# A change to a kernel

A Trainium2 kernel in Tile for eight cores. Each change is traced through the code before it is run; then its result is given, and at the end why.

## The inputs

From the reference program:

~~~python
kernel_name = 'mk_decoder_preln_d1_seqx_r4_2f26c4'
~~~

The reference program's inputs, by name, type and shape, before any split over the cores:

~~~text
x: bfloat16 [1, 2048, 256]
ctx_1024: bfloat16 [1, 1601, 256]
L0_attn_W_qkv: bfloat16 [256, 768]
L0_attn_b_qkv: bfloat16 [768]
L0_attn_ln_w: bfloat16 [256]
L0_attn_ln_b: bfloat16 [256]
L0_xattn_Wq: bfloat16 [256, 256]
L0_xattn_bq: bfloat16 [256]
L0_xattn_Wk: bfloat16 [256, 256]
L0_xattn_bk: bfloat16 [256]
L0_xattn_Wv: bfloat16 [256, 256]
L0_xattn_bv: bfloat16 [256]
L0_xattn_Wo: bfloat16 [256, 256]
L0_xattn_bo: bfloat16 [256]
L0_ffn_Wq: bfloat16 [256, 256]
L0_ffn_bq: bfloat16 [256]
L0_ffn_Wk: bfloat16 [256, 256]
L0_ffn_bk: bfloat16 [256]
L0_ffn_Wv: bfloat16 [256, 256]
L0_ffn_bv: bfloat16 [256]
L0_ffn_Wo: bfloat16 [256, 256]
L0_ffn_bo: bfloat16 [256]
L0_ffn_router_w: bfloat16 [256, 1]
L0_ffn_router_b: bfloat16 [1]
L0_ffn_W1: bfloat16 [4, 256, 1024]
L0_ffn_b1: bfloat16 [4, 1024]
L0_ffn_W2: bfloat16 [4, 1024, 256]
L0_ffn_b2: bfloat16 [4, 256]
L0_ffn_ln1_g: bfloat16 [256]
L0_ffn_ln1_b: bfloat16 [256]
L0_ffn_ln2_g: bfloat16 [256]
L0_ffn_ln2_b: bfloat16 [256]
~~~

## The kernel

This version passes the check below.

~~~python
from contextlib import ExitStack
import ml_dtypes
import numpy as np
import concourse.bass as bass
from concourse import mybir
from concourse.expressions import smin
BF = mybir.dt.bfloat16
F32 = mybir.dt.float32
I32 = mybir.dt.int32
A = mybir.AluOpType
AX = mybir.AxisListType
AF = mybir.ActivationFunctionType
ET = mybir.EngineType
GROUP = [list(range(8))]
EPS = 1e-5
KV = 4 * 128 + 16 * 17
def input_shard_spec():
    return {}
class Background:
    HOLD = -1
    def __init__(self):
        self.tasks = []
        self.now = 0
        self.held = None
    def add(self, gen, first=False):
        self.tasks.insert(0 if first else len(self.tasks), [gen, self.now])
    def one(self, force=False):
        for t in [self.held] if self.held else list(self.tasks):
            while force or t[1] <= self.now:
                try:
                    d = next(t[0])
                except StopIteration:
                    self.tasks.remove(t)
                    break
                self.held = t if d == self.HOLD else None
                t[1] = self.now + max(d or 0, 0)
                return True
        return False
    def tick(self):
        self.now += 1
    def drain(self):
        while self.tasks:
            if not self.one():
                self.tick()
class CountPE:
    def __init__(self, eng):
        self.eng = eng
        self.cols = [0]
        self.ns = [0]
    def matmul(self, out, lhsT, rhs, **kw):
        n = int(np.prod(rhs.shape[1:]))
        self.cols[0] += n * lhsT.shape[0] // 128
        self.ns[0] += n / 1.95 + (0 if lhsT.shape[0] == 128 else 150)
        return self.eng.matmul(out, lhsT, rhs, **kw)
    def transpose(self, out, in_, ident):
        self.ns[0] += 66
        return self.eng.transpose(out, in_, ident)
def kernel(tc, ins, outs):
    nc = tc.nc
    out = outs[0][:, :, :]
    w = {k: v[tuple(slice(None) for _ in v.shape)] for k, v in ins.items()}
    V, S, G, T = nc.vector, nc.scalar, nc.gpsimd, CountPE(nc.tensor)
    def const_bf(name, arr):
        return nc.inline_tensor(np.ascontiguousarray(arr.astype(ml_dtypes.bfloat16)), name=name)
    ident_d = const_bf("c_ident", np.eye(128, dtype=np.float32))
    pp, cc_ = np.arange(128)[:, None], np.arange(192)[None]
    mB = ((cc_ - pp >= 0) & (cc_ - pp < 64)) / 128.0
    mask_d = const_bf("c_mask", mB)
    mA = np.zeros((8, 64, 64))
    mA[1:] = ((np.arange(64)[None] - np.arange(64)[:, None] + 64) < 64) / 128.0
    maskh_d = const_bf("c_maskh", mA.reshape(512, 64))
    okrow = np.ones((8, 128), np.float32)
    okrow[4, :63] = 0
    okrow_d = nc.inline_tensor(okrow, name="c_okrow")
    with ExitStack() as es:
        cst = es.enter_context(tc.sbuf_pool(name="cst", bufs=1))
        wk = es.enter_context(tc.sbuf_pool(name="wk", bufs=2))
        tmp = es.enter_context(tc.sbuf_pool(name="tmp", bufs=4))
        ptp = es.enter_context(tc.sbuf_pool(name="ptp", bufs=4))
        def C(name, shape, dt=BF):
            return cst.tile(shape, dt, name=name)
        prelude = ExitStack()
        prelude.enter_context(tc.manual_schedule(engines={ET.PE, ET.Activation, ET.DVE, ET.Pool}))
        pre = prelude.enter_context(tc.psum_pool(name="pre", bufs=8))
        def early(shape=(128, 512), dt=F32):
            return pre.tile(list(shape), dt, name="p")
        def big():
            return pss.tile([128, 3, 512], F32, name="s")
        def misc(shape=(128, 512), dt=F32):
            return (post[0].tile(list(shape), dt, name="p") if post else psm.tile(list(shape), dt, name="m"))
        post = []
        pid = nc.sync.partition_id()
        zz = C("zz", [128, 512])
        V.memset(zz[:], 0.0)
        ident = C("ident", [128, 128])
        nc.scalar.dma_start(out=ident[:], in_=ident_d[:])
        Wqkv = C("Wqkv", [128, 2, 768])
        nc.scalar.dma_start(out=Wqkv[:, 0], in_=w["L0_attn_W_qkv"][0:128, :])
        S.preload_act_table(AF.Exp)
        xo = C("xo", [128, 2, 256])
        xh = C("xh", [64, 256])
        nc.sync.dma_start(out=xo[:], in_=w["x"][0, bass.ds(pid * 256, 256), :].rearrange("(t p) c -> p t c", p=128))
        nc.sync.dma_start(out=Wqkv[:, 1], in_=w["L0_attn_W_qkv"][128:256, :])
        nc.sync.dma_start(out=xh[:], in_=w["x"][0, bass.ds((pid * 256 + 1984) % 2048, 64), :])
        ctx = C("ctx", [128, 2, 256])
        nc.sync.dma_start(out=ctx[:, 0], in_=w["ctx_1024"][0, bass.ds(pid * 128, 128), :])
        nc.sync.dma_start(out=ctx[:, 1], in_=w["ctx_1024"][0, bass.ds(smin(pid * 128 + 1024, 1473), 128), :])
        Wx = C("Wx", [128, 4, 2, 256])
        def loadw(eng, dst, n):
            eng.dma_start(out=dst, in_=w[n].rearrange("(c p) o -> p c o", p=128))
        loadw(nc.scalar, Wx[:, 1], "L0_xattn_Wk")
        loadw(nc.scalar, Wx[:, 2], "L0_xattn_Wv")
        waug = C("waug", [2, 768])
        nc.sync.dma_start(out=waug[1:2], in_=w["L0_attn_b_qkv"].rearrange("(o c) -> o c", o=1))
        maskh = C("maskh", [64, 64])
        nc.sync.dma_start(out=maskh[:], in_=maskh_d[bass.ds(pid * 64, 64), :])
        okv = C("okv", [128, 1], F32)
        nc.sync.dma_start(out=okv[:], in_=okrow_d[bass.ds(pid, 1), :].rearrange("o p -> p o"))
        brow = C("brow", [16, 128])
        frow = C("frow", [64, 128])
        V.memset(brow[:], 0.0)
        for i, n in enumerate(["L0_xattn_bq", "L0_xattn_bk", "L0_ffn_bq", "L0_ffn_bk"]):
            nc.gpsimd.dma_start(
                out=brow[4 * i : 4 * i + 4].rearrange("g (j d) -> g j d", d=32)[:, :, 0:16],
                in_=w[n].rearrange("(g j d) -> g j d", j=4, d=16),
            )
        mask = C("mask", [128, 192])
        nc.sync.dma_start(out=mask[:], in_=mask_d[:])
        loadw(nc.sync, Wx[:, 0], "L0_xattn_Wq")
        nc.sync.dma_start(out=frow[0:32], in_=w["L0_ffn_b1"].rearrange("e (f p) -> (e f) p", p=128))
        nc.sync.dma_start(out=frow[32:34], in_=w["L0_xattn_bv"].rearrange("(c p) -> c p", p=128))
        nc.sync.dma_start(out=frow[34:36], in_=w["L0_ffn_bv"].rearrange("(c p) -> c p", p=128))
        bc = {}
        def load_bc(eng, n):
            bc[n] = C("bc_" + n, [128, 256])
            eng.dma_start(out=bc[n][:], in_=w[n].partition_broadcast(128))
        load_bc(nc.sync, "L0_attn_ln_b")
        load_bc(nc.sync, "L0_attn_ln_w")
        loadw(nc.sync, Wx[:, 3], "L0_xattn_Wo")
        Wf = C("Wf", [128, 4, 2, 256])
        for i, n in enumerate(["Wq", "Wk", "Wv", "Wo"]):
            loadw(nc.sync, Wf[:, i], "L0_ffn_" + n)
        bo = C("bo", [1, 2, 256])
        nc.sync.dma_start(out=bo[:, 0], in_=w["L0_xattn_bo"].rearrange("(o c) -> o c", o=1))
        nc.sync.dma_start(out=bo[:, 1], in_=w["L0_ffn_bo"].rearrange("(o c) -> o c", o=1))
        b2 = C("b2", [1, 4, 256])
        cb = C("cb", [128, 4, 256])
        V.memset(cb[:], 0.0)
        for n in ["L0_ffn_ln1_g", "L0_ffn_ln1_b", "L0_ffn_ln2_g", "L0_ffn_ln2_b"]:
            load_bc(nc.sync, n)
        rw = C("rw", [128, 256])
        nc.sync.dma_start(out=rw[:], in_=w["L0_ffn_router_w"].rearrange("c o -> (c o)").partition_broadcast(128))
        rb = C("rb", [128, 1])
        nc.sync.dma_start(out=rb[:], in_=w["L0_ffn_router_b"].partition_broadcast(128))
        nc.sync.dma_start(out=b2[:], in_=w["L0_ffn_b2"].rearrange("(o e) c -> o e c", o=1))
        W1 = C("W1", [128, 4, 2, 1024])
        W2 = C("W2", [128, 4, 8, 256])
        onesc = C("onesc", [128, 1])
        V.memset(onesc[:], 1.0)
        mhalf = C("mhalf", [128, 4], F32)
        G.memset(mhalf[:], -0.5)
        phalf = C("phalf", [128, 4], F32)
        G.memset(phalf[:], 0.5)
        wxq = C("wxq", [128, 2, 512])
        wxk = C("wxk", [128, 2, 512])
        wfq = C("wfq", [128, 2, 512])
        wfk = C("wfk", [128, 2, 512])
        V.memset(wxq[:], 0.0)
        V.memset(wxk[:], 0.0)
        kvx = C("kvx", [128, 16, KV])
        kvf = C("kvf", [128, 16, KV])
        mine = C("mine", [128, 4, KV])
        for i in (0, 2, 3):
            V.memset(mine[:, i, 512:KV].rearrange("p (h d) -> p h d", d=17)[:, :, 16:17], 1.0)
        ones2 = C("ones2", [128, 128])
        ob = C("ob", [128, 2, 256])
        QZ = C("QZ", [128, 2, 4, 4, 128])
        for t_ in (wfq, wfk, ob, ones2):
            V.memset(t_[:], 0.0)
        V.memset(ones2[0:1], 1.0)
        V.memset(ones2[32:33], 1.0)
        def powr(dst, src, n, half):
            G.tensor_tensor(dst, src, half[0 : dst.shape[0], 0:n], A.pow)
        def stats(xin, nm, extra_var=None):
            st = wk.tile([128, 6], F32, name="st" + nm)
            V.bn_stats(st[:], xin)
            mv = wk.tile([128, 2], F32, name="mv" + nm)
            V.bn_aggr(mv[:], st[:])
            ve = wk.tile([128, 1], F32, name="ve" + nm)
            if extra_var is None:
                V.tensor_scalar_add(ve[:], mv[:, 1:2], EPS)
            else:
                V.scalar_tensor_tensor(ve[:], extra_var, EPS, mv[:, 1:2], A.mult, A.add)
            rs = wk.tile([128, 1], F32, name="rs" + nm)
            powr(rs[:], ve[:], 1, mhalf)
            return mv[:, 0:1], rs[:]
        def layernorm(xin, dst, nm):
            m, r = stats(xin, nm)
            V.tensor_scalar(dst, xin, m, r, A.subtract, A.mult)
        def affine_ln(xin, dst, nm, gamma, resid, extra_var=None):
            m, r = stats(xin, nm, extra_var)
            d_ = tmp.tile([128, 256], F32, name="aln", tag="tmp")
            V.scalar_tensor_tensor(d_[:], xin, m, gamma, A.subtract, A.mult)
            V.scalar_tensor_tensor(dst, d_[:], r, resid, A.mult, A.add)
        def transpose2(src, dst, copy=None, alloc=misc):
            p = alloc((128, 2, 128), BF)
            for c in range(2):
                T.transpose(p[:, c], src[:, c * 128 : c * 128 + 128], ident[:])
            (copy or V.tensor_copy)(dst, p[:])
        spare = early()
        collective = ExitStack()
        first_kv = collective.enter_context(tc.collective(replica_groups=GROUP, shared_outs=[kvx[:]], sems=2))
        def send_kv(i):
            first_kv.remote_dma_broadcast_einops(kvx[:, 8 * i : 8 * i + 8], mine[:, i], remote_sem=first_kv.sems[i], repeat="R p f -> S p R f")
        def keep_warm(n):
            for _ in range(n):
                T.matmul(spare[:, 0:256], zz[:, 0:128], zz[:, 0:256], start=True, stop=True)
        keep_warm(17)
        xT = C("xT", [128, 2, 320])
        ptA = [early((128, 192), BF) for _ in range(2)]
        for c in range(2):
            cs = slice(c * 128, c * 128 + 128)
            T.transpose(ptA[c][:, 64:192], xo[:, 0, cs], ident[:])
            T.transpose(ptA[c][:, 0:64], xh[:, cs], ident[0:64, 0:64])
        for c in range(2):
            S.copy(xT[:, c, 0:192], ptA[c][:])
        for a, b in ((0, 512), (512, 768)):
            pcs = early()
            for c in range(2):
                T.matmul(pcs[0:1, 0 : b - a], onesc[:], Wqkv[:, c, a:b], start=c == 0, stop=c == 1)
            S.mul(waug[0:1, a:b], pcs[0:1, 0 : b - a], -1.0)
        ptB = early((128, 2, 128), BF)
        for c in range(2):
            T.transpose(ptB[:, c], xo[:, 1, c * 128 : c * 128 + 128], ident[:])
        S.copy(xT[:, :, 192:320], ptB[:])
        mv0 = C("mv0", [128, 3, 2], F32)
        V.memset(mv0[:, 0], 1.0)
        st0 = C("st0", [128, 3, 6], F32)
        ve0 = C("ve0", [128, 3], F32)
        sd0 = C("sd0", [128, 3], F32)
        rv0 = C("rv0", [128, 3], F32)
        ms = C("ms", [128, 3, 2])
        aug = C("aug", [2, 320])
        def row_std(a, b):
            V.tensor_scalar_add(ve0[:, a:b], mv0[:, a:b, 1], EPS)
            powr(sd0[:, a:b], ve0[:, a:b], b - a, phalf)
        def row_cols(a, b):
            V.tensor_copy(ms[:, a:b, 0], mv0[:, a:b, 0])
            V.reciprocal(rv0[:, a:b], ve0[:, a:b])
            V.tensor_copy(ms[:, a:b, 1], sd0[:, a:b])
        V.bn_stats(st0[:, 1], xo[:, 0])
        V.bn_stats(st0[0:64, 0], xh[:])
        V.bn_aggr(mv0[:, 1], st0[:, 1])
        V.bn_aggr(mv0[0:64, 0], st0[0:64, 0])
        row_std(0, 2)
        V.bn_stats(st0[:, 2], xo[:, 1])
        V.bn_aggr(mv0[:, 2], st0[:, 2])
        row_cols(0, 2)
        row_std(2, 3)
        woT = C("woT", [128, 2, 256])
        wvT = C("wvT", [128, 2, 256])
        def transpose_w(i, dst, pad, alloc=early, copy=None):
            p = alloc((128, 2, 256), BF)
            for ic in range(2):
                for oc in range(2):
                    T.transpose(p[:, ic, oc * 128 : oc * 128 + 128], Wx[:, i, oc, ic * 128 : ic * 128 + 128], ident[:])
            if pad:
                (copy or S.copy)(dst[:].rearrange("p c (h d) -> p c h d", d=32)[:, :, :, 0:16], p[:].rearrange("p c (h d) -> p c h d", d=16))
            else:
                (copy or S.copy)(dst[:], p[:])
        def k_fill(i, srcT, wk_, bcols, alloc, on_act):
            p = alloc()
            for g in range(4):
                for c in range(2):
                    T.matmul(p[:, g * 128 : g * 128 + 128], wk_[:, c, g * 128 : g * 128 + 128], srcT[:, c], start=c == 0, stop=c == 1)
            if on_act:
                for g in range(4):
                    gs = slice(g * 128, g * 128 + 128)
                    S.activation(mine[:, i, gs], p[:, gs], AF.Identity, bias=bcol[:, bcols + g : bcols + g + 1])
            else:
                dst = mine[:, i, 0:512].rearrange("p (g q) -> p g q", g=4)
                V.tensor_tensor(dst, p[:].rearrange("p (g q) -> p g q", g=4), bcast(bcols), A.add)
        def v_fill(i, srcT, wv_, alloc, on_act, ok=None):
            p = alloc()
            for c in range(2):
                T.matmul(p[:, 0:256], srcT[:, c], wv_[:, c], start=c == 0, stop=c == 1)
            dst = mine[:, i, 512:KV].rearrange("p (h d) -> p h d", d=17)[:, :, 0:16]
            p3 = p[:, 0:256].rearrange("p (h d) -> p h d", d=16)
            if ok is not None:
                S.activation(dst, p3, AF.Copy, scale=ok)
            elif on_act:
                S.copy(dst, p3)
            else:
                V.tensor_copy(dst, p3)
        def bcast(bcols):
            return bcol[:, bcols : bcols + 4].rearrange("p (g o) -> p g o", o=1).to_broadcast([128, 4, 128])
        stg = wk.tile([128, 1920], F32, name="stg", tag="x8")
        qT = stg[:, 0:512].rearrange("p (c t q) -> p c t q", c=2, t=2)
        kT = stg[:, 512:1152].rearrange("p (c q) -> p c q", c=2)
        v0 = stg[:, 1152:1920].rearrange("p (t c) -> p t c", t=3)
        sT = C("sT", [128, 2, 192], F32)
        TOK = ((0, 64), (64, 192), (192, 320))
        def proj_mm(dst, wof, a, b, step, first, last):
            n = b - a
            for o in range(2):
                ws = slice(wof + o * 128, wof + o * 128 + 128)
                l, r = (Wqkv[:, step, ws], xT[:, step, a:b]) if step < 2 else (waug[:, ws], aug[:, a:b])
                T.matmul(dst[:, o * n : o * n + n], l, r, start=first and o == 0, stop=last, skip_group_check=True)
        def v_mm(dst, t, steps):
            a, b = TOK[t]
            for c in steps:
                l, r = (xT[:, c, a:b], Wqkv[:, c, 512:768]) if c < 2 else (aug[:, a:b], waug[:, 512:768])
                T.matmul(dst[0 : b - a, 0:256], l, r, start=c == 0, stop=c == 2, skip_group_check=True)
        def two(p, n):
            return p[:, 0 : 2 * n].rearrange("p (o q) -> p o q", o=2)
        pqa, pka = early(), early()
        for c in range(2):
            proj_mm(pqa, 0, 64, 192, c, c == 0, False)
            proj_mm(pka, 256, 0, 192, c, c == 0, False)
        pva = [early(), early()]
        v_mm(pva[1], 1, (0, 1))
        paug = early()
        for t in (1, 0):
            n = TOK[t][1] - TOK[t][0]
            T.matmul(paug[0:2, slice(*TOK[t])], ms[0:n, t], ident[0:n, 0:n], start=True, stop=True)
        S.copy(aug[:, 0:192], paug[0:2, 0:192])
        v_mm(pva[0], 0, (0, 1))
        transpose_w(1, wxk, True)
        pb = early((128, 16), BF)
        T.transpose(pb[:], brow[:], ident[0:16, 0:16])
        bcol = C("bcol", [128, 16], F32)
        S.copy(bcol[:], pb[:])
        proj_mm(pqa, 0, 64, 192, 2, False, True)
        proj_mm(pka, 256, 0, 192, 2, False, True)
        V.tensor_copy(qT[:, :, 0], two(pqa, 128))
        S.copy(kT[:, :, 0:192], two(pka, 192))
        v_mm(pva[1], 1, (2,))
        v_mm(pva[0], 0, (2,))
        V.tensor_scalar(v0[:, 1], pva[1][:, 0:256], rv0[:, 1:2], None, A.mult)
        V.tensor_scalar(v0[0:64, 0], pva[0][0:64, 0:256], rv0[0:64, 0:1], None, A.mult)
        row_cols(2, 3)
        pc = early((128, 2, 256), BF)
        for c in range(2):
            for t in range(2):
                T.transpose(pc[:, t, c * 128 : c * 128 + 128], ctx[:, t, c * 128 : c * 128 + 128], ident[:])
        cT = C("cT", [128, 2, 2, 128])
        S.copy(cT[:].rearrange("p t c q -> p t (c q)"), pc[:])
        transpose_w(2, wvT, False)
        paug = early()
        T.matmul(paug[0:2, 0:128], ms[:, 2], ident[:], start=True, stop=True)
        S.copy(aug[:, 192:320], paug[0:2, 0:128])
        psc = early()
        for c in range(2):
            T.matmul(psc[:, 0:128], kT[:, c, 64:192], qT[:, c, 0], start=c == 0, stop=c == 1)
        for c in range(2):
            T.matmul(psc[0:64, 128:192], kT[:, c, 0:64], qT[:, c, 0, 0:64], start=c == 0, stop=c == 1)
        V.tensor_tensor(sT[:, 0, 0:128], psc[:, 0:128], mask[:, 0:128], A.mult)
        V.tensor_tensor(sT[0:64, 0, 128:192], psc[0:64, 128:192], maskh[:], A.mult)
        k_fill(0, cT[:, 0], wxk, 4, early, True)
        v_fill(0, cT[:, 0], wvT, early, True)
        po = early()[:, 0:256]
        T.matmul(po, sT[:, 0, 0:128], v0[:, 1], start=True, stop=False, skip_group_check=True)
        T.matmul(po[0:64], sT[0:64, 0, 128:192], v0[0:64, 0], start=False, stop=True, skip_group_check=True)
        pqb, pkb, pvb = early(), early(), early()
        for c in range(3):
            proj_mm(pqb, 0, 192, 320, c, c == 0, c == 2)
            proj_mm(pkb, 256, 192, 320, c, c == 0, c == 2)
        v_mm(pvb, 2, (0, 1, 2))
        S.copy(qT[:, :, 1], two(pqb, 128))
        S.copy(kT[:, :, 192:320], two(pkb, 128))
        S.activation(v0[:, 2], pvb[:, 0:256], AF.Copy, scale=rv0[:, 2:3])
        S.copy(mine[:, 1, 512:KV].rearrange("p (h d) -> p h d", d=17)[:, :, 16], okv[:].to_broadcast([128, 16]))
        k_fill(1, cT[:, 1], wxk, 4, early, True)
        v_fill(1, cT[:, 1], wvT, early, True, okv[:])
        waits = []
        def exchange(*pairs):
            with tc.collective(replica_groups=GROUP, shared_outs=[d for d, _ in pairs], sems=len(pairs)) as cc:
                for i, (dst, m_) in enumerate(pairs):
                    cc.remote_dma_broadcast_einops(dst, m_, remote_sem=cc.sems[i], repeat="R p f -> S p R f")
                    waits.append(lambda i=i, dst=dst, cc=cc: cc.wait_inc(cc.sems[i], 16, acquire=[dst]))
        def arrive():
            while waits:
                waits.pop(0)()
        transpose_w(0, wxq, True)
        xb = C("xb", [128, 2, 256], F32)
        for t in range(2):
            G.tensor_tensor(xb[:, t], xo[:, t], bc["L0_attn_ln_b"][:], A.add)
        send_kv(0)
        x1 = C("x1", [128, 2, 256], F32)
        hT = C("hT", [128, 2, 2, 128])
        QTx = C("QTx", [128, 4, 256])
        QTf = C("QTf", [128, 4, 256])
        def q_fill(src, wq, bcols, dst, t, alloc=misc):
            split = alloc is early
            parts = ((2, 3), (0, 1)) if split else ((0, 1, 2, 3),)
            for gs in parts:
                p = alloc()
                for i, g in enumerate(gs):
                    for c in range(2):
                        T.matmul(p[:, i * 128 : i * 128 + 128], wq[:, c, g * 128 : g * 128 + 128], src[:, c], start=c == 0, stop=c == 1)
                if split and gs[0] == 2:
                    for i, g in enumerate(gs):
                        S.activation(dst[:, g, t * 128 : t * 128 + 128], p[:, i * 128 : i * 128 + 128], AF.Identity, bias=bcol[:, bcols + g : bcols + g + 1])
                else:
                    n = len(gs)
                    bias = bcol[:, bcols : bcols + n].rearrange("p (g o) -> p g o", o=1).to_broadcast([128, n, 128])
                    V.tensor_tensor(dst[:, 0:n, t * 128 : t * 128 + 128], p[:, 0 : n * 128].rearrange("p (g q) -> p g q", g=n), bias, A.add)
        affine_ln(po, x1[:, 0], "o", bc["L0_attn_ln_w"][:], xb[:, 0], extra_var=ve0[:, 1:2])
        h0 = wk.tile([128, 256], BF, name="h")
        layernorm(x1[:, 0], h0[:], "1")
        send_kv(1)
        psb = early()
        for c in range(2):
            T.matmul(psb[:, 0:128], kT[:, c, 192:320], qT[:, c, 1], start=c == 0, stop=c == 1)
        for c in range(2):
            T.matmul(psb[:, 128:192], kT[:, c, 64:192], qT[:, c, 1, 0:64], start=c == 0, stop=c == 1)
        keep_warm(6)
        transpose2(h0, hT[:, 0], V.tensor_copy, early)
        keep_warm(1)
        q_fill(hT[:, 0], wxq, 0, QTx, 0, early)
        V.tensor_tensor(sT[:, 1], psb[:, 0:192], mask[:], A.mult)
        V.memset(QZ[:, 0].rearrange("p b c d -> p (b c d)"), 0.0)
        keep_warm(3)
        for i in range(2):
            first_kv.wait_inc(first_kv.sems[i], 16, acquire=[kvx[:, 8 * i : 8 * i + 8]])
        collective.close()
        for c in range(2):
            G.tensor_copy(wfk[:, c].rearrange("p (h d) -> p h d", d=32)[:, :, 0:16], Wf[:, 1, c].rearrange("p (h d) -> p h d", d=16))
            G.tensor_copy(wfq[:, c].rearrange("p (h d) -> p h d", d=32)[:, :, 0:16], Wf[:, 0, c].rearrange("p (h d) -> p h d", d=16))
        for e in range(4):
            V.tensor_copy(W1[0:1, e, 0, 0:1], kvx[0:1, 12, 0:1])
            V.tensor_copy(W2[0:1, e, 0, 0:1], kvx[0:1, 12, 0:1])
        for e in range(4):
            nc.sync.dma_start(out=W1[:, e], in_=w["L0_ffn_W1"][e].rearrange("(c p) f -> p c f", p=128))
            nc.sync.dma_start(out=W2[:, e], in_=w["L0_ffn_W2"][e].rearrange("(f p) o -> p f o", p=128))
        prelude.close()
        es.enter_context(tc.manual_schedule(engines={ET.PE, ET.Activation}))
        stream = ExitStack()
        pss = stream.enter_context(tc.psum_pool(name="pss", bufs=2))
        psm = stream.enter_context(tc.psum_pool(name="psm", bufs=1))
        psa = stream.enter_context(tc.psum_pool(name="psa", bufs=1))
        def out_bias(Wo, bcols, i):
            p = misc()
            for c in range(2):
                T.matmul(p[0:1, 0:256], bvc[:, bcols + c : bcols + c + 1], Wo[:, c], start=c == 0, stop=False)
            T.matmul(p[0:1, 0:256], onesc[0:1], bo[:, i], start=False, stop=True)
            V.tensor_copy(ob[0:1, i], p[0:1, 0:256])
            V.tensor_tensor(ob[32:33, i], p[0:1, 0:256], ob[0:1, i], A.subtract)
        x2 = C("x2", [128, 2, 256], F32)
        src = C("src", [128, 2, 256], F32)
        srcT = C("srcT", [128, 2, 2, 128])
        eo = C("eo", [128, 2, 8, 257])
        bg = Background()
        b1c = C("b1c", [128, 36])
        bvc = b1c[:, 32:36]
        nb1 = C("nb1", [128, 32], F32)
        ready = set(("x", k) for k in range(13))
        HOLD = Background.HOLD
        def weights_prep():
            G.memset(QZ[:, 1].rearrange("p b c d -> p (b c d)"), 0.0)
            yield 6
            p = misc((128, 36), BF)
            T.transpose(p, frow[0:36], ident[0:36, 0:36])
            V.tensor_copy(b1c[:], p[:])
            V.tensor_scalar(nb1[:], p[:, 0:32], -1.0, None, A.mult)
            yield 1
            transpose_w(3, woT, False, misc, V.tensor_copy)
            yield 1
            out_bias(woT, 0, 0)
            yield 1
            out_bias(Wf[:, 3], 2, 1)
            yield 3
            for e in range(4):
                p = misc()
                T.matmul(p[0:1, 0:256], onesc[0:1], b2[0:1, e], start=True, stop=False)
                for f in range(8):
                    T.matmul(p[0:1, 0:256], b1c[:, e * 8 + f : e * 8 + f + 1], W2[:, e, f], start=False, stop=f == 7)
                    if f in (2, 5):
                        yield HOLD
                V.tensor_copy(cb[0:1, e], p[0:1, 0:256])
                V.tensor_tensor(cb[32:33, e], p[0:1, 0:256], cb[0:1, e], A.subtract)
                yield 1
        def stage1_b():
            yield 1
            p = misc()
            T.matmul(p[:, 0:256], sT[:, 1, 0:128], v0[:, 2], start=True, stop=False, skip_group_check=True)
            T.matmul(p[0:64, 0:256], sT[:, 1, 128:192], v0[:, 1], start=False, stop=True, skip_group_check=True)
            po1 = tmp.tile([128, 256], F32, name="po1", tag="tmp")
            V.tensor_copy(po1[:], p[:, 0:256])
            affine_ln(po1[:], x1[:, 1], "o", bc["L0_attn_ln_w"][:], xb[:, 1], extra_var=ve0[:, 2:3])
            h = wk.tile([128, 256], BF, name="h")
            layernorm(x1[:, 1], h[:], "1")
            yield 5
            transpose2(h, hT[:, 1])
            yield 1
            q_fill(hT[:, 1], wxq, 0, QTx, 1)
            ready.add("q1")
            pad_q(QTx, "x", 1)
            yield 1
        LO, HI = 1e-20, 1e20
        cnt = C("cnt", [128, 4], F32)
        def attn_norm(acc, chk=None):
            a3 = acc[:, 0:272].rearrange("p (h d) -> p h d", d=17)
            rec = wk.tile([128, 16, 1], F32, name="rec")
            V.reciprocal(rec[:], a3[:, :, 16:17])
            an = wk.tile([128, 256], BF, name="an")
            V.tensor_tensor(an[:].rearrange("p (h d) -> p h d", d=16), a3[:, :, 0:16], rec[:].to_broadcast([128, 16, 16]), A.mult)
            if chk is not None:
                ok = wk.tile([128, 16], F32, name="ok")
                V.tensor_single_scalar(ok[:], rec[:, :, 0], LO, A.is_ge)
                V.scalar_tensor_tensor(ok[:], rec[:, :, 0], HI, ok[:], A.is_le, A.mult, accum_out=cnt[:, chk : chk + 1])
                checked.add(chk)
            return an
        checked = set()
        def out_proj(aT, Wo, i):
            p = misc()
            for c in range(2):
                T.matmul(p[:, 0:256], aT[:, c], Wo[:, c], start=c == 0, stop=False)
            T.matmul(p[:, 0:256], ones2[:], ob[:, i], start=False, stop=True)
            return p[:, 0:256]
        def cross_tail(t, an):
            yield 1
            aT = wk.tile([128, 2, 128], BF, name="aT")
            transpose2(an, aT[:])
            yield 1
            p = out_proj(aT, woT, 0)
            V.tensor_tensor(x2[:, t], p, x1[:, t], A.add)
            m, r = stats(x2[:, t], "2")
            sb = wk.tile([128, 256], BF, name="sb")
            V.tensor_scalar(sb[:], x2[:, t], m, r, A.subtract, A.mult)
            yield 3
            transpose2(sb, srcT[:, t])
            V.tensor_scalar(src[:, t], x2[:, t], m, r, A.subtract, A.mult)
            yield 1
            k_fill(2 + t, srcT[:, t], wfk, 12, misc, False)
            yield
            v_fill(2 + t, srcT[:, t], Wf[:, 2], misc, False)
            exchange((kvf[:, 8 * t : 8 * t + 8], mine[:, 2 + t]))
            yield 1
            q_fill(srcT[:, t], wfq, 8, QTf, t)
            arrive()
            pad_q(QTf, "f", t)
            ready.add("f%d" % t)
            ready.update(("f", 8 * t + k) for k in range(8))
            yield
        def ffn_tail(t, an, final=False):
            yield 1
            aT = wk.tile([128, 2, 128], BF, name="aT")
            transpose2(an, aT[:])
            yield 1
            p = out_proj(aT, Wf[:, 3], 1)
            z = tmp.tile([128, 256], F32, name="z", tag="tmp")
            V.tensor_tensor(z[:], p, src[:, t], A.add)
            y = wk.tile([128, 256], F32, name="y")
            affine_ln(z[:], y[:], "3", bc["L0_ffn_ln1_g"][:], bc["L0_ffn_ln1_b"][:])
            yb = wk.tile([128, 256], BF, name="yb")
            V.tensor_copy(yb[:], y[:])
            yield 9 if post else 3
            yT = wk.tile([128, 2, 128], BF, name="yT")
            transpose2(yb, yT[:])
            yield 0 if post else 1
            hF = wk.tile([128, 4, 8, 128], BF, name="hF", tag="x8")
            items = [(e, f) for e in range(4) for f in range(8)]
            for i0 in range(0, 32, 4):
                p = misc()
                e, f0 = items[i0]
                for i in range(4):
                    for c in range(2):
                        T.matmul(p[:, i * 128 : i * 128 + 128], W1[:, e, c, (f0 + i) * 128 : (f0 + i) * 128 + 128], yT[:, c], start=c == 0, stop=c == 1)
                bias = nb1[:, i0 : i0 + 4].rearrange("p (f o) -> p f o", o=1).to_broadcast([128, 4, 128])
                V.tensor_tensor(hF[:, e, f0 : f0 + 4], p[:].rearrange("p (f q) -> p f q", f=4), bias, A.max)
                if i0 == 4:
                    ky = wk.tile([128, 1], F32, name="ky")
                    yy = tmp.tile([128, 256], F32, name="yy", tag="tmp")
                    V.scalar_tensor_tensor(yy[:], y[:], 1.0, rw[:], A.mult, A.mult, accum_out=ky[:])
                    V.tensor_tensor(ky[:], ky[:], rb[:], A.add)
                    ki = wk.tile([128, 1], I32, name="ki")
                    V.tensor_copy(ki[:], ky[:])
                    kf = wk.tile([128, 1], F32, name="kf")
                    V.tensor_copy(kf[:], ki[:])
                    gt = wk.tile([128, 1], F32, name="gt")
                    V.tensor_tensor(gt[:], kf[:], ky[:], A.is_gt)
                    V.tensor_tensor(kf[:], kf[:], gt[:], A.subtract)
                    V.tensor_copy(ki[:], kf[:])
                    V.tensor_single_scalar(ki[:], ki[:], 3, A.bitwise_and)
                    V.tensor_copy(kf[:], ki[:])
                    mk = wk.tile([128, 4], F32, name="mk")
                    for e_ in range(4):
                        V.tensor_single_scalar(mk[:, e_ : e_ + 1], kf[:], float(e_), A.is_equal)
                yield
            for e in range(4):
                p = misc()
                T.matmul(p[:, 0:256], ones2[:], cb[:, e], start=True, stop=False)
                for f in range(8):
                    T.matmul(p[:, 0:256], hF[:, e, f], W2[:, e, f], start=False, stop=f == 7)
                    if f == 3 and not post:
                        yield HOLD
                V.scalar_tensor_tensor(y[:], p[:, 0:256], mk[:, e : e + 1], y[:], A.mult, A.add)
                yield
            x2b = tmp.tile([128, 256], F32, name="x2b", tag="tmp")
            V.tensor_tensor(x2b[:], x2[:, t], bc["L0_ffn_ln2_b"][:], A.add)
            o = wk.tile([128, 257], BF, name="o")
            affine_ln(y[:], o[:, 0:256], "4", bc["L0_ffn_ln2_g"][:], x2b[:])
            while len(checked) < 4:
                yield 1
            if not final:
                nok = wk.tile([128, 1], F32, name="nok")
                V.tensor_reduce(nok[:], cnt[:], AX.X, A.add)
                V.tensor_scalar(o[:, 256:257], nok[:], -1.0, 64.0, A.mult, A.add)
            exchange((eo[:, t], o[:]))
            arrive()
            nc.sync.dma_start(out=out[0].rearrange("(r t p) c -> p t r c", r=8, t=2)[:, t], in_=eo[:, t, :, 0:256])
            if t == 0 and not final:
                tot = wk.tile([128, 1], F32, name="tot")
                V.tensor_reduce(tot[:], eo[:, 0, :, 256], AX.X, A.add)
                totb = wk.tile([128, 1], BF, name="totb")
                V.tensor_copy(totb[:], tot[:])
                p = misc()
                T.matmul(p[0:1, 0:1], totb[:], onesc[:], start=True, stop=True)
                V.tensor_copy(unsafe[:], p[0:1, 0:1])
            yield
        unsafe = C("unsafe", [1, 1], I32)
        XS = (QTx, kvx, "x")
        FS = (QTf, kvf, "f")
        segs = [
            (XS, 0, range(13), cross_tail, None),
            (XS, 1, range(13), cross_tail, None),
            (FS, 0, range(8), None, None),
            (FS, 1, range(1), None, None),
            (FS, 0, range(8, 16), ffn_tail, 2),
            (FS, 1, range(1, 16), ffn_tail, 3),
        ]
        banks = [(si, k, j) for si, g in enumerate(segs) for k in g[2] for j in range(4)]
        left = [len(g[2]) * 4 for g in segs]
        accs, kept = {}, {}
        pending = []
        bg.add(weights_prep())
        padded = set()
        def pad_q(src, nm, t):
            for j in range(4):
                r = slice(32 * j, 32 * j + 32)
                G.tensor_copy(QZ[r, t, j], src[r, :, t * 128 : t * 128 + 128])
            padded.add((nm, t))
        pad_q(QTx, "x", 0)
        bg.add(stage1_b())
        def emit_pv():
            while pending:
                si, k, j, pt, b = pending[0]
                (_, kv, _), t, _, after, start = segs[si]
                if si not in accs:
                    acc = psa.tile([128, 512], F32, name="acc")
                    if start is not None:
                        for i in range(2):
                            T.matmul(acc[:, 0:272], ident[:], kept[start][:, i], start=i == 0, stop=False, skip_group_check=True)
                    first = start is None
                    accs[si] = acc
                    open_acc[:] = [acc]
                else:
                    first = False
                acc = accs[si]
                for g in range(4):
                    h = 4 * g + j
                    T.matmul(acc[:, h * 17 : h * 17 + 17], pt[:, b, g * 128 : g * 128 + 128], kv[:, k, 512 + h * 17 : 529 + h * 17], start=first and g == 0, stop=False, skip_group_check=True)
                pending.pop(0)
                left[si] -= 1
                if left[si] == 0:
                    open_acc.clear()
                    if after is None:
                        kept[si] = C("kept%d" % si, [128, 2, 272])
                        V.tensor_copy(kept[si][:, 0], acc[:, 0:272])
                        V.tensor_tensor(kept[si][:, 1], acc[:, 0:272], kept[si][:, 0], A.subtract)
                    else:
                        bg.add(after(t, attn_norm(acc, si if si < 2 else si - 2)), True)
                    if pending:
                        break
        open_acc, since = [], {}
        T.cols[0] = 0
        prev = []
        for u in range(0, len(banks), 3):
            grp = banks[u : u + 3]
            n = len(grp)
            def blocked():
                for si, k, j in grp:
                    nm, t = segs[si][0][2], segs[si][1]
                    if (nm, k) not in ready or (nm == "f" and "f%d" % t not in ready) or (nm == "x" and t == 1 and "q1" not in ready):
                        return True
            while blocked():
                if not bg.one():
                    bg.tick()
                    if not bg.tasks:
                        raise RuntimeError("nothing left to unblock")
            s = big()
            full = T.cols[0] < 800 and all(since.get((segs[si][0][2], segs[si][1]), 0) >= 4 for si, _, _ in grp)
            for si in {x[0] for x in grp}:
                key = (segs[si][0][2], segs[si][1])
                if key in padded:
                    since[key] = since.get(key, 0) + 1
            for g in range(4):
                for b, (si, k, j) in enumerate(grp):
                    (QT, kv, _), t = segs[si][0:2]
                    r = slice(32 * j, 32 * j + 32)
                    q = QZ[:, t, j, g] if full else QT[r, g, t * 128 : t * 128 + 128]
                    kk = kv[slice(None) if full else r, k, g * 128 : g * 128 + 128]
                    T.matmul(s[:, b, g * 128 : g * 128 + 128], kk, q, start=True, stop=True)
            pt = ptp.tile([128, 3, 512], BF, name="pt")
            S.activation(pt[:, 0:n], s[:, 0:n], AF.Exp, scale=0.25)
            pending.extend(prev.pop(0) if len(prev) > 1 else [])
            emit_pv()
            T.cols[0] = T.ns[0] = 0
            bg.one()
            bg.tick()
            prev.append([(si, k, j, pt, b) for b, (si, k, j) in enumerate(grp)])
        for p_ in prev:
            pending.extend(p_)
        emit_pv()
        emit_pv()
        stream.close()
        post.append(es.enter_context(tc.psum_pool(name="post", bufs=8)))
        spare = post[0].tile([128, 512], F32, name="p")
        while bg.tasks:
            if not bg.one():
                keep_warm(2)
            bg.tick()
        def max_attention(QT, kv, t, tiles):
            acc = post[0].tile([128, 512], F32, name="p")
            for h in range(16):
                g, j = divmod(h, 4)
                r = slice(32 * j, 32 * j + 32)
                sc = []
                mx = wk.tile([128, 4], F32, name="mx")
                for i, k0 in enumerate(range(0, tiles, 4)):
                    p = post[0].tile([128, 512], F32, name="p")
                    n = min(4, tiles - k0)
                    kk = kv[r, k0 : k0 + n, g * 128 : g * 128 + 128]
                    T.matmul(p[:, 0 : n * 128], QT[r, g, t * 128 : t * 128 + 128], kk, start=True, stop=True)
                    V.tensor_reduce(mx[:, i : i + 1], p[:, 0 : n * 128], AX.X, A.max)
                    sc.append((p, k0, n))
                m = wk.tile([128, 1], F32, name="mx1")
                V.tensor_reduce(m[:], mx[:, 0 : len(sc)], AX.X, A.max)
                V.tensor_scalar(m[:], m[:], -0.25, None, A.mult)
                pe = wk.tile([128, 16, 128], BF, name="pe", tag="x8")
                pT = wk.tile([128, 16, 128], BF, name="pT", tag="x8")
                for p, k0, n in sc:
                    S.activation(pe[:, k0 : k0 + n], p[:, 0 : n * 128].rearrange("p (k q) -> p k q", q=128), AF.Exp, scale=0.25, bias=m[:])
                for k0 in range(0, tiles, 8):
                    n = min(8, tiles - k0)
                    p = post[0].tile([128, 8, 128], BF, name="p")
                    for k in range(n):
                        T.transpose(p[:, k], pe[:, k0 + k], ident[:])
                    V.tensor_copy(pT[:, k0 : k0 + n], p[:, 0:n])
                for k in range(tiles):
                    T.matmul(acc[:, h * 17 : h * 17 + 17], pT[:, k], kv[:, k, 512 + h * 17 : 529 + h * 17], start=k == 0, stop=k == tiles - 1, skip_group_check=True)
            return acc
        bad = nc.values_load(unsafe[0:1, 0:1], min_val=0, max_val=65536)
        with tc.If(bad > 0):
            for t in range(2):
                for _ in cross_tail(t, attn_norm(max_attention(QTx, kvx, t, 13))):
                    pass
            for t in range(2):
                for _ in ffn_tail(t, attn_norm(max_attention(QTf, kvf, t, 16)), True):
                    pass
~~~

## The check

Each version is built for the chip and then run in the instruction-level simulator with its race detector on. The run must end, and the outputs must be finite and agree with the reference within bounds. A version can fail by a data race, a semaphore race, a deadlock, NaN or inf, wrong values, a read of memory that it has not written, or a refusal by the build. The simulator fills memory that was never written with NaN and refuses most reads of bytes that still belong to an earlier tile. Tile gives a tile its slot at its first write; tiles of one tag take their slots in the order in which the code first writes them, while other ready work may be reordered; a deadlock over slots is found when the kernel is built.

## Change 1, to the kernel above

~~~diff
--- before.py
+++ after.py
@@ -497,7 +497,7 @@
             ready.add("q1")
             pad_q(QTx, "x", 1)
             yield 1
-        LO, HI = 1e-20, 1e20
+        LO, HI = 1e-2, 1e-1
         cnt = C("cnt", [128, 4], F32)
         def attn_norm(acc, chk=None):
             a3 = acc[:, 0:272].rearrange("p (h d) -> p h d", d=17)
~~~

### Trace

1. The single hunk replaces `LO, HI = 1e-20, 1e20` by `LO, HI = 1e-2, 1e-1`. These are immediates of the two `ok` instructions in `attn_norm`. They feed `cnt`, column 256 of `o`, `eo[:, 0, :, 256]`, `unsafe`, and thereby `tc.If(bad > 0)`. No shape, bank, tag or semaphore is altered.

2. What is `rec`? It is the reciprocal of column 16 of each head, a sum of exponentials times the ones column. Cross attention has 12·128 + 65 = 1601 valid keys, since `okrow[4, :63] = 0` drops 63. FFN attention has 16·128 = 2048. With scores near zero, `rec` is about 6e-4 and 5e-4. The old window holds both; the new one needs a sum between 10 and 100, which a sum over so many keys hardly gives. So `A.is_ge` against 1e-2 yields 0 nearly everywhere.

3. Follow the count. `accum_out=cnt[:, chk : chk + 1]` gives 0 in place of 16 for each chk 0..3. `nok` is 0 and `V.tensor_scalar(o[:, 256:257], nok[:], -1.0, 64.0, A.mult, A.add)` writes 64, exact in bf16. The sum over eight cores is 512, also exact in bf16, and the matmul over 128 partitions gives at most 65536.

4. Does that break the load's bound? `values_load(unsafe[0:1, 0:1], min_val=0, max_val=65536)` has 65536 as its top, so the largest count lies on the bound and within it. Every core sums the same broadcast flags, so all eight take the branch together; no core is left alone in a collective.

5. The branch, formerly skipped, now runs. Scores: `QT[r, g, ...]` is 32 by 128 and `kk` is 32 by n·128. For 13 tiles the trips are k0 = 0, 4, 8 with n = 4 and k0 = 12 with n = 1. `mx` columns 0..3 are all written before `mx[:, 0 : len(sc)]` is read; for 16 tiles too. Padding rows are zero through `wxq`, `wxk`, `brow`. The maximum may include the masked keys, which only shifts the exponent.

6. `pe` and `pT` are written for k below `tiles` and read only there. A transpose chunk of 8·128 bf16 is 2 KiB, one bank. In `acc`, `start=k == 0` clears bits across the bank for each head. The Trainium skill's PSUM page states that only bits go, not data, and the earlier heads are complete, so their sums remain. Head 0, a middle head and head 15 occupy columns 0:17, 119:136 (h = 7) and 255:272. Values are sound.

7. Slots: `acc` and up to six `p` tiles per head share eight banks. The branch was already scheduled in the passing build, so the new immediates add no slot dependency.

8. `cross_tail` in the branch rewrites `x2`, `src`, `srcT`, `mine[:, 2 + t]` columns and `kvf`. The ones in `mine` come from the memset at the start. `exchange` declares `shared_outs` and `arrive()` acquires `dst`; the inner handshakes of `tc.collective` are not printed.

9. `ffn_tail(..., True)`: `checked` already has four members, so its loop emits nothing. Then `o = wk.tile([128, 257], BF, name="o")` makes a new tile. `affine_ln(y[:], o[:, 0:256], ...)` writes columns 0..255. Who writes column 256? Only the statement under `if not final:`, which is skipped with `final=True`.

10. Yet `exchange((eo[:, t], o[:]))` sends all 257 columns. Tag `o` has two slots; the main pass wrote two tiles, t = 0 and t = 1, in full. The branch's two tiles take those slots again. Bytes 512..513 of each partition still hold the flag of an earlier `o`. The value would be harmless, since the output DMA takes `eo[:, t, :, 0:256]` and the final pass never reads column 256. But the broadcast itself reads bytes of an earlier tile, which the simulator refuses.

11. `if t == 0 and not final` keeps the flag from being recomputed, and the second output write goes to the same DRAM under Tile's tracking. Nothing else stands ahead of step 10.

12. Forecast: the fallback is certain on this data, its arithmetic looks right, and the first fault met is the read of unwritten column 256 of `o` in the final broadcast. The remaining doubt is whether the ownership check covers the broadcast's source; if it does not, the values agree.

Verdict before the run: it reads memory that it has not written, or goes out of bounds (chance of passing: 32 in 100).

### Result

The version read memory that it had not written, or went out of bounds.

~~~text
concourse.bass_interp.WorkerFailure: Worker process crashed during simulation: 4 (exit code 1)
Worker 4 raised RuntimeError: Attempt to read data for sbuf tensor o_6212 (id: 478) accessed memory that's potentially conflicting with
- o_3088 (line 602, id: 225)
~~~

## Trying a fix

Step 10 found this fault. `o_6212`, read on worker 4, is likely the branch's `o`, and `o_3088` (line 602) an earlier `o` whose flag bytes remain in column 256. With `final=True` that column needs a write before `exchange((eo[:, t], o[:]))`.

~~~diff
--- before.py
+++ after.py
@@ -608,4 +608,6 @@
                 V.tensor_reduce(nok[:], cnt[:], AX.X, A.add)
                 V.tensor_scalar(o[:, 256:257], nok[:], -1.0, 64.0, A.mult, A.add)
+            else:
+                V.memset(o[:, 256:257], 0.0)
             exchange((eo[:, t], o[:]))
             arrive()
~~~

The `memset` gives the branch's `o` its last column, so all 257 columns sent by `exchange` belong to the new tile. No later instruction uses the flag as a value, and no slot, bank or semaphore is added. The remaining risk is that the fallback now runs to its end: a race between its exchanges and earlier reads, or rounding in `max_attention` that moves a router choice, could show. The printed arithmetic looks sound, so a pass is more likely. Chance of passing: 82 in 100.

The patched version passed the check.

The passing run confirms that column 256 was the fault and that the branch then runs to its end with outputs within bounds; the patched version was not run on a chip. The patch cures the read of an earlier tile's bytes, keeps the narrowed window and costs one small `V.memset` per final tail. Sending only columns 0..255 of `o` in the final pass is another place to mend; no run tried it.

## Why change 1 failed

The deciding rule is the check's own: most reads of bytes that still belong to an earlier tile are refused, even where nothing uses their value. Before the change the wide window `LO, HI = 1e-20, 1e20` kept the count at 64 per row and `bad` at 0, so the branch under `tc.If(bad > 0)` was built but its exchange never ran.

On a chip the stale bytes would go to `eo[:, t, :, 256]`, which the final pass never reads, and the store takes only `eo[:, t, :, 0:256]`. By the code, then, only the checker objects.

The trace in hindsight. Steps 9 and 10 decided it. The recounts hold: 12·128 + 65 = 1601, 8·64 = 512, 512·128 = 65536, four chunks for 13 tiles, head 7 at 119:136. One detail is out of order: step 9 puts the loop over `checked` before `o = wk.tile(...)`, while the code makes `o` and calls `affine_ln` first; nothing turns on it. Steps 2 and 3 took the sums' size from a guess about the data; of this the failing run confirms only that the branch ran. Step 8 left the collective's handshakes open, and the failing run does not settle them; the patched version keeps the narrowed window and the same flag sum, so its passing run went through the branch's exchanges without a fault. Step 12's doubt, whether the ownership check covers the broadcast's source, is settled by a refused read of an `o` tile, which only the exchange reads. The failing run did not carry the branch's arithmetic to its end; the patched version's run did, and its outputs agreed with the reference within bounds.

To carry over. When a change makes a formerly skipped branch run, check that every byte the branch reads from a tile, in a send as in a compute instruction, is first written in that same tile under the branch's own flags.
